# A change to a kernel

A Trainium2 kernel in raw Bass. Each change is traced through the code before it is run; then its result is given, and at the end why.

## The inputs

From the reference program:

~~~python
kernel_name = 'mk_seq_postln_d1_jaxref_r4_906d6c'
~~~

The reference program's inputs, by name, type and shape:

~~~text
L0_attn_x: float32 [8, 512, 256]
L0_attn_W_in: float32 [256, 768]
L0_attn_b_in: float32 [768]
L0_attn_short_w: float32 [768, 3]
L0_attn_short_b: float32 [768]
L0_attn_W1: float32 [3, 64]
L0_attn_b1: float32 [64]
L0_attn_f1: float32 [64]
L0_attn_W2: float32 [64, 64]
L0_attn_b2: float32 [64]
L0_attn_f2: float32 [64]
L0_attn_W3: float32 [64, 256]
L0_attn_b3: float32 [256]
L0_attn_filter_bias: float32 [256]
L0_attn_W_out: float32 [256, 256]
L0_attn_b_out: float32 [256]
L0_ffn_gate_w: float32 [16, 256]
L0_ffn_w1: float32 [16, 128, 256]
L0_ffn_w3: float32 [16, 128, 256]
L0_ffn_w2: float32 [16, 256, 128]
L0_ffn_sw1: float32 [128, 256]
L0_ffn_sw3: float32 [128, 256]
L0_ffn_sw2: float32 [256, 128]
~~~

## The kernel

This version passes the check below. Parts that the changes do not touch are left out, as marked.

~~~python
from contextlib import ExitStack
import numpy as np
import concourse.bass as bass
from concourse import mybir
F32 = mybir.dt.float32
F32R = mybir.dt.float32r
I32 = mybir.dt.int32
U32 = mybir.dt.uint32
ALU = mybir.AluOpType
ACT = mybir.ActivationFunctionType
AXX = mybir.AxisListType.X
P = 128
B, L, D = 8, 512, 256
TT = L // P
DC = D // P
UC = 3 * DC
NF = L // 2 // P
HF = 64
E, TOPK, HID = 16, 4, 128
PARTS = TOPK + 1
NTOK = B * L
ROW = D + 2
UNROLL = 8
AT_H, AT_A, AT_Y = 2, 4, 5
PAIRS = UNROLL // 2
RING = 2 * UNROLL
# ... lines 27 to 33 left out
TFULL = (CUTS[0] * L * TOPK - E * (P - 1)) // P // UNROLL
GTILE = [CUTS[1] * L * TOPK // P // UNROLL * UNROLL]
GTILE.append(NTILE - GTILE[0])
SPARE = NTILE - B * L * TOPK // P
REGION = B * L + P
NROWS = E * REGION + SPARE * P
SEG = NCLASS * E
W13, W2 = E * DC * 2 * HID, E * D
# ... lines 42 to 47 stand in the diff
PI2_HI, PI2_MID, PI2_LO = 6.28125, 0.0019350051879882812, 3.019916050561733e-07
PI_MAX = 3.1415925
def shape_constants():
    n = np.concatenate([np.arange(0, L, 2), np.arange(1, L, 2)])
# ... lines 52 to 83 left out
def after(eng, sem, value):
    if not isinstance(value, int) or value > 0:
        eng.wait_ge(sem, value)
# ... lines 87 to 90 left out
def build(nc, io, out):
    ctx = ExitStack()
    with ctx:
        def sb(name, shape, dt=F32):
            return ctx.enter_context(nc.sbuf_tensor(name, shape, dt))
        def sem(name):
            return ctx.enter_context(nc.semaphore(name))
        rows_d = nc.dram_tensor("expert_rows", [NROWS, ROW], F32, kind="Internal").ap()
        parts_d = nc.dram_tensor("token_parts", [NTOK * PARTS + NPAD, D], F32, kind="Internal").ap()
        w_out = sb("w_out", [P, DC, D])
# ... lines 101 to 106 stand in the diff
        fpar = sb("fpar", [HF, 4])
        bout = sb("bout", [P, D])
        ident = sb("ident", [P, P])
        tri = sb("tri", [P, P])
# ... lines 111 to 113 left out
        dest = sb("dest", [P, TT * TOPK], I32)
# ... lines 115 to 131 left out
        row = sb("row", [P, TT, TOPK, ROW])
        x1T = sb("x1T", [P, DC, L])
# ... lines 134 to 146 left out
        aT = sb("aT", [P, L])
# ... lines 148 to 168 left out
        tab_row = bout[0:1, 0:NTILE].bitcast(I32)
        tab_e = sb("tab_e", [1, 2 * AT_Y + NTILE + 2 * UNROLL], I32)
        pad_row = sb("pad_row", [1, E], I32)
# ... lines 172 to 180 stand in the diff
            w_in_lo = ab_("w_in_lo", [P, DC, 3 * D], F32R)
            xT_hi = ab_("xT_hi", [P, DC, L], F32R)
            xT = as_read("xT", [P, DC, L])
            xT_lo = ab_("xT_lo", [P, DC, L], F32R)
            spec = ab_("spec", [P, NF, 2, 2 * D])
            even = ab_("even", [P, NF, 2 * D])
            V = ab_("V", [P, 2, 2 * D])
# ... lines 188 to 218 stand in the diff
                             "ld_ffn", "ld_moe", "ld_route", "ld_dump"))
        ld_xT, ld_xhi, pool_xlo = sem("ld_xT"), sem("ld_xhi"), sem("pool_xlo")
        first_hi, first_lo = sem("first_hi"), sem("first_lo")
        ld_xtok = sem("ld_xtok")
        ln_bn, ln_mv, ln_var, ln_sd, ln_rstd, ln_nmr = (
            sem(n) for n in ("ln_bn", "ln_mv", "ln_var", "ln_sd", "ln_rstd", "ln_nmr"))
        k_mm, k_arg, k_sin, k_filt, k_fwd, k_even, k_sum, zeroed = (
            sem(n) for n in ("k_mm", "k_arg", "k_sin", "k_filt", "k_fwd", "k_even", "k_sum", "zeroed"))
        pe_u, pe_fwd, pe_y, pe_x1T, pe_gate, pe_h, pe_zT, pe_o, pe_sh, pe_rank = (
            sem(n) for n in ("pe_u", "pe_fwd", "pe_y", "pe_x1T", "pe_gate", "pe_h", "pe_zT", "pe_o",
                             "pe_sh", "pe_rank"))
        act_u, act_s, act_even, act_x1T, act_exp, act_silu, act_zT, act_x1, act_row = (
            sem(n) for n in ("act_u", "act_s", "act_even", "act_x1T", "act_exp", "act_silu", "act_zT", "act_x1", "act_row"))
        dve_V, dve_mul, dve_prod, dve_Y, dve_conv, dve_z, dve_y, dve_lg, dve_aT, dve_top, dve_r, dve_acc, dve_slot, dve_row = (
            sem(n) for n in ("dve_V", "dve_mul", "dve_prod", "dve_Y", "dve_conv", "dve_z", "dve_y", "dve_lg", "dve_aT", "dve_top",
# ... lines 234 to 240 stand in the diff
        t_xT, t_h, t_aT, t_y = (sem(n) for n in ("t_xT", "t_h", "t_aT", "t_y"))
# ... lines 242 to 248 stand in the diff
        end_mv, end_var, end_root, end_nmr = (sem(n) for n in ("end_mv", "end_var", "end_root", "end_nmr"))
        end_ld = [sem(f"end_ld{t}") for t in range(TT)]
        pe_sum, act_sum = sem("pe_sum"), sem("act_sum")
        ARG_N, TOP_N, SLOT_N = 7, 2 * TT + 4, 5
        TAB_AT = ((0, 3, 7, 11), (17, 22, 26, 30))
        ZEROED = 8 + UC
        BATCH_ROWS = 16 * TT * TOPK
# ... lines 256 to 288 left out
        def has_next(i):
            return not (isinstance(i, int) and i >= B - 1)
        def two_next(i):
            return not (isinstance(i, int) and i >= B - 2)
        def is_end(i):
            return isinstance(i, int) and i == B - 1
        def has_this(i):
            return not (isinstance(i, int) and i == B)
        def x1_bank(i, c):
            return c if is_end(i) else 6 + c
# ... lines 299 to 305 stand in the diff
                    turn(g, j, q, h, *b)
                    if b:
                        last(*b, 2 * j)
# ... lines 309 to 340 left out
        def _(sp):
# ... lines 342 to 371 left out
            def body(i, q, h):
# ... lines 373 to 376 left out
                if isinstance(i, int) and i == LAST_B + 1:
# ... lines 378 to 381 left out
                    for n in range(NPART):
                        sp.dma_start(w13_lo[:, n * PART:(n + 1) * PART].bitcast(F32).rearrange("p (e c n) -> p e c n", e=k, c=DC),
                                     io["w13"][n * k:(n + 1) * k].rearrange("e (c p) n -> p e c n", p=P)).then_inc(ld_w13[n], 16)
                    sp.wait_ge(pe_fwd, 2 * NF * B)
                    sp.wait_ge(dve_Y, 2 * NF * B)
                    sp.dma_start(w2_lo[:, :].bitcast(F32).rearrange("p (e d) -> p e d", e=E),
                                 io["w2"].rearrange("e h d -> h e d")).then_inc(ld_w2, 16)
                    table_row(0)
                if has_next(i):
                    sp.wait_ge(dve_r, 2 * (i + 1))
# ... lines 392 to 396 left out
            sp.wait_ge(scattered, BATCH_ROWS * CUTS[0])
            sp.wait_ge(tab_ready, 32)
            sp.wait_ge(dve_r, 2 * B)
            first_row, pad_at, calls = [], [], []
            def turn(g, j, q, h, *b):
                if not back(g, j, q, h, 0):
# ... lines 403 to 409 stand in the diff
                    first_row[:] = load_several(sp, tab_row[0:1, bass.ds(g * UNROLL, UNROLL)], UNROLL,
                                                f"row{len(calls)}", NROWS - P)
                after(sp, t_a, 2 * (g * PAIRS + j + 1) - RING)
                for u in (2 * j, 2 * j + 1):
                    sp.dma_start(xt[:, q * UNROLL + u, :], rows_d[bass.ds(first_row[u], P), :]).then_inc(ld_xt[q * UNROLL + u], 16)
                if isinstance(g, int) and 3 <= g < 3 + SPREAD:
# ... lines 416 to 459 left out
        def _(pool):
# ... lines 461 to 485 left out
            def body(i, q, h):
                if is0(i):
                    pool.dma_start(w13_hi[:, :].rearrange("p (e c n) -> p e c n", e=E, c=DC),
                                   io["w13"].rearrange("e (c p) n -> p e c n", p=P)).then_inc(ld_moe, 16)
                    pool.dma_start(w2_hi[:, :].rearrange("p (e d) -> p e d", e=E),
                                   io["w2"].rearrange("e h d -> h e d")).then_inc(ld_moe, 16)
# ... lines 492 to 499 left out
                if not is0(i):
                    pool.wait_ge(dve_slot, SLOT_N * i)
                    pool.wait_ge(dve_row, 3 * i)
                    late = isinstance(i, int) and i >= B - 1
# ... lines 504 to 506 left out
                    for n in range(TT * TOPK):
                        if late and n % TOPK == 0:
                            pool.wait_ge(act_row, TT * (i - 1) + n // TOPK + 1)
                        scatter(n, 1 - q, row_of(i - 1))
# ... lines 511 to 517 stand in the diff
                if pair:
                    _, v, q_, _, k = pair
                    pool.wait_ge(t_goes, k + 1)
                    pool.wait_ge(t_yc, k + 1)
                    pool.sem_inc(pool_seen, 1)
                    for u in (2 * v, 2 * v + 1):
                        pool.indirect_dma_start(
                            out=parts_d,
                            out_offset=bass.IndirectOffsetOnAxis(ap=goes[:, q_ * UNROLL + u:q_ * UNROLL + u + 1].bitcast(U32), axis=0),
                            in_=ty[:, u, :], in_offset=None
# ... lines 528 to 544 left out
        def _(pe_e):
            te_ = nc.tensor
            def forward(f, src, done, i=0):
                for s in range(2):
# ... lines 549 to 551 left out
                    for part in range(2):
                        for t in range(2):
                            mm = te_.matmul(ps[:, part * D:(part + 1) * D],
# ... lines 555 to 557 left out
            def project_u(i, pieces=range(UC)):
                for n in pieces:
# ... lines 560 to 570 left out
                    for c in range(DC):
                        for part, (w, x) in enumerate(((w_in_hi, xT_hi), (w_in_lo, xT_hi), (w_in_hi, xT_lo))):
                            mm = te_.matmul(bank[n % 2][:, :], w[:, c, m * P:(m + 1) * P], x[:, c, :],
                                            start=(c == 0 and part == 0), stop=(c == DC - 1 and part == 2))
                    mm.then_inc(pe_u, 1)
            def first_piece(m):
                for part, (w, x) in enumerate(((w_in_hi, xT_hi), (w_in_lo, xT_hi), (w_in_hi, xT_lo))):
                    pe_e.wait_ge(first_lo if part else first_hi, (2 + DC, DC, DC + 1)[part])
                    for c in range(DC):
                        mm = te_.matmul(bank[0][:, :], w[:, c, m * P:(m + 1) * P], x[:, c, :],
                                        start=(c + part == 0), stop=(c == DC - 1 and part == 2))
                mm.then_inc(pe_u, 1)
            def transpose_z(i):
# ... lines 584 to 587 left out
                for t in range(TT):
                    at = t // 2 + (t % 2) * 2 * P
                    for c in range(DC):
                        mm = te_.transpose(bank[zT_bank(i) + t // 2][:, (t % 2) * D + c * P:(t % 2) * D + (c + 1) * P],
# ... lines 592 to 594 left out
            def project_out(i):
                pe_e.wait_ge(dve_y, DC * (i + 1))
                for t in range(TT):
                    for c in range(DC):
                        mm = te_.matmul(bank[4 + t // 2][:, (t % 2) * D:(t % 2 + 1) * D],
                                        yx[:, c, t * P:(t + 1) * P], w_out[:, c, :],
                                        start=(c == 0), stop=(c == DC - 1))
                    if t % 2:
                        mm.then_inc(pe_o, 1)
            pe_e.wait_ge(ld_net, 16 * 3)
            te_.matmul(bank[4][0:HF, :], fw1, pe, start=True, stop=True).then_inc(k_mm, 1)
# ... lines 606 to 608 left out
            te_.matmul(bank[5][0:HF, :], fw2, h1T, start=True, stop=True).then_inc(k_mm, 1)
# ... lines 610 to 613 left out
            for t in range(TT):
                at = t // 2 + (t % 2) * 2 * P
                mm = te_.matmul(bank[2 + t // 2][:, (t % 2) * D:(t % 2 + 1) * D], h2T[:, at:at + 2 * P - 1:2],
                                fw3, start=True, stop=True)
                if t % 2:
                    mm.then_inc(k_mm, 1)
# ... lines 620 to 630 left out
            def body(i, q, h):
                if has_this(i):
                    pe_e.wait_ge(act_zT, 2 * (i + 1))
                    after(pe_e, dve_aT, i - 1)
                    for f in range(NF):
                        if is0(i):
                            pe_e.wait_ge(k_sum, 2 * (f + 1))
# ... lines 638 to 643 stand in the diff
                        gates(i)
                if has_this(i):
                    after(pe_e, dve_r, 2 * i)
                    for f in range(NF):
                        pe_e.wait_ge(dve_Y, 2 * (NF * i + f + 1))
                        for c in range(DC):
                            for s in range(2):
                                for part in range(2):
                                    mm = te_.matmul(bank[4 + c][:, s * 2 * P:(s + 1) * 2 * P],
                                                    Y[:, f, s, part * D + c * P:part * D + (c + 1) * P],
                                                    inv[:, part * NF + f, s * 2 * P:(s + 1) * 2 * P],
                                                    start=(f + s + part == 0), stop=(f == NF - 1 and s + part == 2))
                            if f == NF - 1:
                                mm.then_inc(pe_y, 1)
                if is_end(i):
                    ranks(i, 6)
                    project_out(i)
# ... lines 661 to 669 stand in the diff
                if has_next(i):
                    transpose_z(i + 1)
                if has_this(i) and not is_end(i):
                    project_out(i)
# ... lines 674 to 679 stand in the diff
                    pe_e.wait_ge(dve_acc, 2 * (i - 1))
                elif has_this(i):
                    pe_e.wait_ge(dve_V, 2 * NF * (i + 1))
                else:
                    pe_e.wait_ge(dve_slot, SLOT_N * (i - 1))
                for c in range(DC):
                    for t in range(TT):
                        mm = te_.transpose(bank[x1_bank(i, c)][:, t * P:(t + 1) * P],
                                           x1[1 - q][:, t, c * P:(c + 1) * P], ident[:, :])
                    mm.then_inc(pe_x1T, 1)
            def gates(i, to=0):
                pe_e.wait_ge(act_x1T, 2 * i)
                if has_next(i):
                    pe_e.wait_ge(act_u, UC * (i + 2))
                    after(pe_e, dve_acc, 2 * (i - 1))
                for t in range(TT):
                    for c in range(DC):
                        mm = te_.matmul(bank[to][:, t * E:(t + 1) * E], x1T[:, c, t * P:(t + 1) * P],
                                        gate[:, c, :], start=(c == 0), stop=(c == DC - 1))
                mm.then_inc(pe_gate, 1)
# ... lines 700 to 713 stand in the diff
            def ranks(i, to):
                pe_e.wait_ge(dve_top, TOP_N * i)
                if has_next(i):
                    pe_e.wait_ge(act_zT, 2 * (i + 2))
                for s in range(TT + 1):
                    at = TT - s
                    mm = te_.matmul(bank[to][:, 0:(TT + 1) * E], (ones if s else tri)[:, :],
                                    maskp[:, at:at + TT + 1, :].rearrange("p t e -> p (t e)"),
                                    start=(s == 0), stop=(s == TT))
                mm.then_inc(pe_rank, 1)
# ... lines 724 to 730 stand in the diff
                te_.matmul(ps, x_hi, w_lo, start=False, stop=False)
                return te_.matmul(ps, x_lo, w_hi, start=False, stop=last)
            expert, calls, summed = [], [], []
            def load_experts(g):
                calls.append(g)
                n = 2 * (PAIRS - AT_H + AT_Y)
                expert[:] = load_several(pe_e, tab_e[0:1, bass.ds(g * UNROLL, n)], n, f"expert{len(calls)}", E - 1)
            def turn(g, j, q, h, *b):
# ... lines 739 to 741 left out
                if pair:
                    _, v, _, _, k = pair
                    if isinstance(k, int) and k == 0:
                        pe_e.wait_ge(dve_slot, SLOT_N * B)
# ... lines 746 to 748 left out
                    for a in range(2):
                        mm = te_.transpose(bank[4 + v % 2][:, a * P:(a + 1) * P], ta[:, v % 2, a, :], ident[:, :])
                    mm.then_inc(t_aT, 1)
                pair = back(g, j, q, h, AT_H)
# ... lines 753 to 760 stand in the diff
                        for c in range(DC):
                            at = bass.ds(e * (DC * 2 * HID) + c * 2 * HID, 2 * HID)
                            mm = products((w13_hi[:, at], w13_lo[:, at]),
# ... lines 764 to 774 stand in the diff
                        for c in range(DC):
                            mm = te_.transpose(bank[j % 2][:, (a * DC + c) * P:(a * DC + c + 1) * P], xt[:, at, c * P:(c + 1) * P],
                                               ident[:, :])
                    mm.then_inc(t_xT, 1)
                pair = back(g, j, q, h, AT_Y)
                if pair:
                    _, v, _, _, k = pair
                    if isinstance(k, int) and k == 0:
                        pe_e.wait_ge(dve_acc, 2 * B)
                    pe_e.wait_ge(t_alo, k + 1)
                    for a in range(2):
                        at = bass.ds(expert[2 * j + a] * D, D)
                        mm = products((w2_hi[:, at], w2_lo[:, at]), (taT_hi[:, v % 2, a, :], taT_lo[:, v % 2, a, :]),
                                      bank[6 + v % 2][:, a * D:(a + 1) * D], True, True)
                    mm.then_inc(t_y, 1)
# ... lines 790 to 792 left out
            def sum_one(b, t):
# ... lines 794 to 802 left out
                for k in range(PARTS):
                    mm = te_.matmul(bank[4 + t // 2][:, 0:D], ident[:, :], part[k], start=(k == 0), stop=(k == PARTS - 1))
                mm.then_inc(pe_sum, 1)
# ... lines 806 to 814 left out
        def _(act):
            sc = nc.scalar
# ... lines 817 to 829 left out
            def short_conv(i, q):
                def first_tap(n):
# ... lines 832 to 840 left out
                    sc.activation(dst, up[n][:, 0:L], ACT.Identity, bias=s_b[:, m:m + 1],
                                  scale=tap(0, m)).then_inc(act_s, 1)
# ... lines 843 to 855 left out
            def x0_taps(i):
                after(act, dve_prod, 2 * NF * i)
                for n in range(VC, UC):
                    sc.activation(prodA[:, n - VC, :], up[n][:, 1:L + 1], ACT.Identity, scale=tap(1, ORDER[n])).then_inc(act_tap, 1)
                act.wait_ge(act_s, UC * (i + 1))
                for n in range(VC, UC):
                    act.wait_ge(act_tap, 2 * DC * i + n - VC + 1)
                    sc.activation(up[n][:, 2:], up[n][:, 2:], ACT.Identity, scale=tap(2, ORDER[n])).then_inc(act_tap, 1)
            def store_acc(i, q):
                act.wait_ge(dve_acc, 2 * (i + 1))
                sc.dma_start(parts_d[bass.ds(i * L * PARTS, L * PARTS), :].rearrange("(t p k) d -> p t k d", p=P, k=PARTS)[:, :, TOPK, :],
                             acc[:, :, :]).then_inc(stored[q], 16)
            def copy_zT(i):
                after(act, pe_fwd, 2 * NF * i)
                for h in range(2):
                    act.wait_ge(pe_zT, 2 * i + h + 1)
                    sc.copy(zt[:, 2 * h:2 * h + 2, :].rearrange("p t d -> p (t d)"), bank[zT_bank(i) + h][:, :]).then_inc(act_zT, 1)
            def copy_even(n, f, src, done):
                act.wait_ge(src, 2 * (NF * n + f) + 1)
                after(act, dve_V, 2 * (NF * (n - 1) + f + 1))
                sc.copy(even[:, f, :], bank[SUMS[f][0]][:, :]).then_inc(done, 1)
# ... lines 877 to 881 left out
            def body(i, q, h):
                if has_this(i):
                    copy_even(i, 0, pe_fwd, act_even)
                if not is0(i):
                    act.wait_ge(ln_nmr, i)
                    after(act, dve_acc, 2 * (i - 2))
                    for t in range(TT):
                        sc.activation(x1[1 - q][:, t, :], r[:, t, :], ACT.Identity, bias=nmr[:, t:t + 1],
                                      scale=rstd[:, t:t + 1]).then_inc(act_x1, 1)
                if has_this(i):
                    copy_even(i, 1, pe_fwd, act_even)
                if has_this(i) and not (is0(i) or is1(i)):
# ... lines 894 to 920 stand in the diff
                    fill_rows(i - 1, 1 - q)
# ... lines 922 to 936 stand in the diff
            def turn(g, j, q, h, *b):
                pair = back(g, j, q, h, AT_A)
                if pair:
                    _, v, _, _, k = pair
                    act.wait_ge(t_aT, k + 1)
                    sc.copy(taT_hi[:, v % 2, :, :].rearrange("p a t -> p (a t)"), bank[4 + v % 2][:, 0:2 * P]).then_inc(t_ahi, 1)
                pair = back(g, j, q, h, AT_H)
                if pair:
                    _, v, _, _, k = pair
                    act.wait_ge(t_h, k + 1)
                    sc.activation(tsl[:, v % 2, :, :], bank[2 + v % 2][:, :].rearrange("p (a n) -> p a n", a=2)[:, :, 0:HID],
                                  ACT.Silu).then_inc(t_sl, 1)
                if b and j == 1:
                    copy_sum(b[0], b[1], 1)
                pair = back(g, j, q, h, 0)
                if pair:
# ... lines 953 to 958 stand in the diff
                    sc.copy(goes[:, at:at + 2], xt[:, at:at + 2, D + 1].bitcast(I32)).then_inc(t_goes, 1)
                pair = back(g, j, q, h, AT_Y)
                if pair:
                    g_, v, _, _, k = pair
                    act.wait_ge(t_y, k + 1)
                    for u in (2 * v, 2 * v + 1):
                        after(act, res_out[u], 16 * g_)
                    sc.copy(ty[:, 2 * v:2 * v + 2, :].rearrange("p a d -> p (a d)"), bank[6 + v % 2][:, :]).then_inc(t_yc, 1)
            def copy_sum(b, q, t):
                act.wait_ge(pe_sum, pe_sums(b, t))
                sc.copy(s1[q][:, t, :], bank[4 + t // 2][:, 0:D]).then_inc(act_sum, 1)
            def finish(b, q, h, half):
# ... lines 971 to 973 left out
                for t in range(half * END_HALF, (half + 1) * END_HALF):
                    sc.activation(ob[q][:, t, :], s1[q][:, t, :], ACT.Identity, bias=nmr[:, t:t + 1],
                                  scale=rstd[:, t:t + 1]).then_inc(act_x1, 1)
            def store(b, q):
                act.wait_ge(act_x1, TT * (B + b + 1))
                sc.dma_start(out[bass.ds(b, 1)].rearrange("o (t p) d -> p (o t) d", p=P), ob[q]).then_inc(stored[q], 16)
# ... lines 980 to 988 left out
            def end():
# ... lines 990 to 997 left out
                for n in range(END_HALF):
                    sc.activation(ob[q][:, n, :], s1[q][:, n, :], ACT.Identity, bias=nmr[:, n:n + 1],
                                  scale=rstd[:, n:n + 1]).then_inc(act_x1, 1)
# ... lines 1001 to 1004 left out
                sc.activation(ob[q][:, t, :], s1[q][:, t, :], ACT.Identity, bias=nmr[:, t:t + 1],
                              scale=rstd[:, t:t + 1]).then_inc(act_x1, 1)
            tiles(act, turn, 2, None, last, end)
        @block.vector
        def _(dve):
# ... lines 1010 to 1097 left out
            def product(i, f):
# ... lines 1099 to 1107 left out
                ve.tensor_tensor(prodA[:, :, :], V[:, :, :], spec[:, f, :, :], ALU.mult).then_inc(dve_mul, 1)
                ve.tensor_tensor(split(prodB[:, :, :]), split(V[:, :, :]), split(spec[:, f, :, :])[:, :, ::-1, :],
                                 ALU.mult).then_inc(dve_mul, 1)
# ... lines 1111 to 1118 left out
            def body(i, q, h):
# ... lines 1120 to 1128 left out
                if is_end(i):
                    top(i)
                if has_this(i):
                    after(dve, pe_o, 2 * i)
                    for c in range(DC):
                        dve.wait_ge(pe_y, DC * i + c + 1)
                        dve.wait_ge(pool_conv, 2 * DC * (i + 1))
                        ve.scalar_tensor_tensor(yx[:, c, :].rearrange("p (m s) -> p m s", s=2),
                                                bank[4 + c][:, :].rearrange("p (s m) -> p m s", s=2), f_bias[:, c:c + 1],
                                                x0[q][:, c, :].rearrange("p (m s) -> p m s", s=2),
# ... lines 1139 to 1168 stand in the diff
                    top(i)
                    gated(i)
                residual(i)
                if not is0(i):
                    add_shared(i, q, h)
                norm_scales(i)
                if not is0(i):
                    slots(i, q, h, 6)
                    end_rows(i - 1)
            def low13(n):
                if n % (PART // LOW) == 0:
                    dve.wait_ge(ld_w13[n // (PART // LOW)], 16)
                at = slice(n * LOW, (n + 1) * LOW)
                ve.tensor_tensor(w13_lo[:, at], w13_lo[:, at].bitcast(F32), w13_hi[:, at].bitcast(F32),
                                 ALU.subtract).then_inc(lo_made, 1)
            def low2(n):
                if n == 0:
                    dve.wait_ge(ld_w2, 16)
                at = slice(n * LOW, (n + 1) * LOW)
                ve.tensor_tensor(w2_lo[:, at], w2_lo[:, at].bitcast(F32), w2_hi[:, at].bitcast(F32),
                                 ALU.subtract).then_inc(lo_made, 1)
            def logits(i, at=0):
                lgt = bank[at][:, 0:TT * E].rearrange("p (t e) -> p t e", e=E)
                dve.wait_ge(pe_gate, i)
                ve.tensor_reduce(out=lmax[:, :], in_=lgt, axis=AXX, op=ALU.max).then_inc(dve_lg, 1)
                dve.wait_ge(dve_lg, 2 * i - 1)
                ve.tensor_tensor(lg[:, :, :], lgt, lmax[:, :].unsqueeze(2).broadcast_to([P, TT, E]),
                                 ALU.subtract).then_inc(dve_lg, 1)
            def top(i):
                n0 = TOP_N * (i - 1)
                dve.wait_ge(act_exp, i)
                dve.sem_inc(dve_seen, 1)
                for t in range(TT):
                    ve.max(m8[:, t, :], ex[:, t, :]).then_inc(dve_top, 1)
                dve.wait_ge(dve_top, n0 + TT)
                ve.tensor_reduce(out=den[:, :], in_=m8[:, :, 0:TOPK], axis=AXX, op=ALU.add).then_inc(dve_top, 1)
                for t in range(TT):
                    ve.max_index(i8[:, t, :], m8[:, t, :], ex[:, t, :]).then_inc(dve_top, 1)
                dve.wait_ge(dve_top, n0 + 2 * TT + 1)
                ve.reciprocal(rden[:, :], den[:, :]).then_inc(dve_top, 1)
                ve.tensor_tensor(onehot[:, :, :, :],
                                 eidx[:, :].unsqueeze(1).unsqueeze(1).broadcast_to([P, TT, TOPK, E]),
                                 i8[:, :, 0:TOPK].unsqueeze(3).broadcast_to([P, TT, TOPK, E]),
                                 ALU.is_equal).then_inc(dve_top, 1)
                dve.wait_ge(dve_top, n0 + 2 * TT + 3)
                after(dve, pe_rank, i - 1)
                ve.tensor_reduce(out=maskp[:, TT:2 * TT, :], in_=onehot[:, :, :, :].rearrange("p t k e -> p t e k"),
# ... lines 1216 to 1222 stand in the diff
                    dve.wait_ge(pe_sh, 2 * (i - 1) + a + 1)
                    ve.tensor_tensor(acc[:, 2 * a:2 * a + 2, :], bank[at + a][:, :].rearrange("p (t d) -> p t d", d=D),
                                     x1[1 - q][:, 2 * a:2 * a + 2, :], ALU.add).then_inc(dve_acc, 1)
            def slots(i, q, h, at):
                n0 = SLOT_N * (i - 1)
                rank = bank[at][:, 0:(TT + 1) * E].rearrange("p (t e) -> p t e", e=E)
                dve.wait_ge(pe_rank, i)
                ve.tensor_tensor(slot_e[:, :, :], rank[:, 0:TT, :], base[:, :].unsqueeze(1).broadcast_to([P, TT, E]),
                                 ALU.add).then_inc(dve_slot, 1)
                dve.wait_ge(dve_slot, n0 + 1)
                ve.tensor_tensor(base[:, :], base[:, :], rank[:, TT, :], ALU.add).then_inc(dve_slot, 1)
                ve.tensor_tensor(onehot[:, :, :, :], onehot[:, :, :, :],
                                 slot_e[:, :, :].unsqueeze(2).broadcast_to([P, TT, TOPK, E]), ALU.mult).then_inc(dve_slot, 1)
                dve.wait_ge(dve_slot, n0 + 3)
                ve.tensor_reduce(out=slot_f[:, :], in_=onehot[:, :, :, :].rearrange("p t k e -> p (t k) e"),
                                 axis=AXX, op=ALU.add).then_inc(dve_slot, 1)
                dve.wait_ge(dve_slot, n0 + 4)
                ve.tensor_copy(slot[1 - q][:, :], slot_f[:, :]).then_inc(dve_slot, 1)
                if not isinstance(i, int) and q == 0:
                    ve.tensor_copy(cuts[:, 0:2, :], cuts[:, 2:3, :].broadcast_to([P, 2, E])).then_inc(cut_made, 1)
                    dve.wait_ge(cut_made, 2 * h - 3)
                    dve.wait_ge(dve_slot, n0 + 2)
# ... lines 1245 to 1247 left out
            def residual(i):
                after(dve, act_x1, TT * i)
                dve.wait_ge(pool_xb, i + 1)
                for a in range(2):
                    dve.wait_ge(pe_o, 2 * i + a + 1)
                    ve.tensor_tensor(r[:, 2 * a:2 * a + 2, :].rearrange("p t d -> p (t d)"), bank[4 + a][:, :],
                                     xtok[:, 2 * a:2 * a + 2, :].rearrange("p t d -> p (t d)"), ALU.add).then_inc(dve_r, 1)
                dve.wait_ge(dve_r, 2 * (i + 1))
                for t in range(TT):
                    norm_stats(r, t)
# ... lines 1258 to 1264 stand in the diff
                               ).then_inc(dve_row, 1)
                dve.wait_ge(dve_row, 3 * i + 2)
                ve.tensor_scalar(dest[:, :], dest[:, :], L * PARTS, None, ALU.add).then_inc(dve_row, 1)
            def table(g, parts=range(4)):
# ... lines 1269 to 1304 left out
            def turn(g, j, q, h, *b):
# ... lines 1306 to 1315 left out
                if pair:
                    _, v, q_, _, k = pair
                    dve.wait_ge(t_sl, k + 1)
                    for a in range(2):
                        ve.scalar_tensor_tensor(ta[:, v % 2, a, :], bank[2 + v % 2][:, (2 * a + 1) * HID:(2 * a + 2) * HID],
                                                xt[:, q_ * UNROLL + 2 * v + a, D:D + 1], tsl[:, v % 2, a, :],
                                                ALU.mult, ALU.mult).then_inc(t_a, 1)
                pair = back(g, j, q, h, 0)
                if pair:
                    _, v, _, _, k = pair
                    dve.wait_ge(t_xhi, k + 1)
# ... lines 1327 to 1332 stand in the diff
                else:
                    dve.wait_ge(ld_last[t], 16 * (b + 1))
                dve.wait_ge(act_x1, TT * (B + b - 1))
                n = dve_adds(b, t)
                dst, src = s1[q][:, t, :], yb_end[t] if is_last(b) else yb[t]
                fifth = acc[:, t, :] if is_last(b) else src[:, TOPK * D:PARTS * D]
                ve.tensor_tensor(src[:, 0:2 * D], src[:, 0:2 * D], src[:, 2 * D:4 * D], ALU.add).then_inc(f_add, 1)
                dve.wait_ge(f_add, n + 1)
                ve.tensor_tensor(dst, src[:, 0:D], src[:, D:2 * D], ALU.add).then_inc(f_add, 1)
# ... lines 1342 to 1348 left out
            def norm_end(b):
                dve.wait_ge(f_root, b + 1)
                ve.scalar_tensor_tensor(nmr[:, :], msum[:, :], -0.5, rstd[:, :], ALU.mult, ALU.mult).then_inc(ln_nmr, 1)
            def half_var(half):
# ... lines 1353 to 1359 left out
                ve.tensor_tensor(mdiff[:, at], mdiff[:, at], mdiff[:, at], ALU.mult).then_inc(end_mv, 1)
                dve.wait_ge(end_mv, n + 3)
                ve.tensor_scalar(var[:, at], var[:, at], 1.0 / D, EPS, ALU.mult, ALU.add).then_inc(end_mv, 1)
                dve.wait_ge(end_mv, n + 5)
                ve.scalar_tensor_tensor(var[:, at], mdiff[:, at], 0.25, var[:, at], ALU.mult, ALU.add).then_inc(end_var, 1)
            def half_end(half):
                at = slice(half * END_HALF, (half + 1) * END_HALF)
                dve.wait_ge(end_root, half + 1)
                ve.scalar_tensor_tensor(nmr[:, at], msum[:, at], -0.5, rstd[:, at], ALU.mult, ALU.mult).then_inc(end_nmr, 1)
# ... lines 1369 to 1429 left out
~~~

## The check

Each version is built for the chip and then run in the instruction-level simulator with its race detector on. The run must end, and the outputs must be finite and agree with the reference within bounds. A version can fail by a data race, a semaphore race, a deadlock, NaN or inf, wrong values, a read of memory that it has not written, or a refusal by the build. The simulator fills memory that was never written with NaN and refuses most reads of bytes that still belong to an earlier tile.

## Change 1, to the kernel above

~~~diff
--- before.py
+++ after.py
@@ -42,6 +42,10 @@
 NPART = 4
 PART = W13 // NPART
 LOW = 1024
+PIECE = 512
+LOW_BANKS = (0, 1, 5, 4, 5, 0, 1, 4)
+GAP = 48
+LOW_PE = W13 - len(LOW_BANKS) * PIECE
 NPAD = (E + SPARE) * P
 EPS = 1e-5
 ROUND = 1.5 * 2.0 ** 23
@@ -101,6 +105,10 @@
         gate = sb("gate", [P, DC, E])
         sw13 = sb("sw13", [P, DC, 2 * HID])
         sw2 = sb("sw2", [P, D])
+        def as_read(name, shape, dt=F32):
+            with nc.sbuf_tensor(name, shape, dt) as place:
+                return place
+        end_parts = as_read("end_parts", [P, TT * TOPK * D])
         w13_hi = sb("w13_hi", [P, W13], F32R)
         w2_hi = sb("w2_hi", [P, W2], F32R)
         chan = sb("chan", [P, 5 * UC + DC])
@@ -172,9 +180,6 @@
         with ExitStack() as half:
             def ab_(name, shape, dt=F32):
                 return half.enter_context(nc.sbuf_tensor(name, shape, dt))
-            def as_read(name, shape):
-                with nc.sbuf_tensor(name, shape, F32) as place:
-                    return place
             up = [ab_(f"up{q}", [P, L + 2]) for q in range(UC)]
             w_in_hi = ab_("w_in_hi", [P, DC, 3 * D], F32R)
             w_in = as_read("w_in", [P, DC, 3 * D])
@@ -188,31 +193,36 @@
             x1c = ab_("x1c", [P, DC, L])
             vc = ab_("vc", [P, DC, L])
             zt = ab_("zt", [P, TT, D])
+            x0 = [ab_("x0_0", [P, DC, L])]
+            row_end = ab_("row_end", [P, TT * TOPK * (ROW - D)])
             prodA = ab_("prodA", [P, 2, 2 * D])
             prodB = ab_("prodB", [P, 2, 2 * D])
-            x0 = [ab_(f"x0_{q}", [P, DC, L]) for q in range(2)]
+            x0.append(ab_("x0_1", [P, DC, L]))
             Y = ab_("Y", [P, NF, 2, 2 * D])
             mats = ab_("mats", [P, TT + 2 * NF, L])
             fwd, inv = mats[:, 0:TT, :], mats[:, TT:, :]
             yx = ab_("yx", [P, DC, L])
         w13_lo = sb("w13_lo", [P, W13], F32R)
         w2_lo = sb("w2_lo", [P, W2], F32R)
-        xt = sb("xt", [P, RING, ROW])
+        gap = sb("gap", [P, GAP])
+        row_last = sb("row_last", [P, TT, TOPK, ROW])
         goes = sb("goes", [P, RING], I32)
+        aT_last = as_read("aT_last", [P, L])
         ty = sb("ty", [P, UNROLL, D])
         ta = sb("ta", [P, 2, 2, HID])
+        minus = as_read("minus", [P, P], F32R)
         tsl = sb("tsl", [P, 2, 2, HID])
         xtT_hi = sb("xtT_hi", [P, 2, 2, DC, P], F32R)
         xtT_lo = sb("xtT_lo", [P, 2, 2, DC, P], F32R)
         taT_hi = sb("taT_hi", [P, 2, 2, P], F32R)
         taT_lo = sb("taT_lo", [P, 2, 2, P], F32R)
-        row_last = sb("row_last", [P, TT, TOPK, ROW])
+        xt = sb("xt", [P, RING, ROW])
         later = row_last[:, :, :, :].rearrange("p t k r -> p (t k r)")
         ob = [later[:, 0:TT * D].rearrange("p (t d) -> p t d", d=D), xtok[:, :, :]]
         more_parts = later[:, TT * D:(TT + PARTS) * D]
         yb = [early[:, t * PARTS * D:(t + 1) * PARTS * D] for t in range(TT - 1)] + [more_parts]
         s1 = [r, x1[0]]
-        yb_end = [w13_hi[:, t * TOPK * D:(t + 1) * TOPK * D].bitcast(F32) for t in range(TT)]
+        yb_end = [end_parts[:, t * TOPK * D:(t + 1) * TOPK * D] for t in range(TT)]
         bank = [ctx.enter_context(nc.psum_tensor(f"bank{q}", [P, 512], F32)) for q in range(8)]
         ld_net, ld_net2, ld_decay, ld_ident, ld_win, ld_chan, ld_fwd, ld_inv, ld_out, ld_ffn, ld_moe, ld_route, ld_dump = (
             sem(n) for n in ("ld_net", "ld_net2", "ld_decay", "ld_ident", "ld_win", "ld_chan", "ld_fwd", "ld_inv", "ld_out",
@@ -234,7 +244,7 @@
                              "dve_r", "dve_acc", "dve_slot", "dve_row"))
         pool_xb, pool_conv, pool_seen, dve_seen = (sem(n) for n in ("pool_xb", "pool_conv", "pool_seen", "dve_seen"))
         act_tap = sem("act_tap")
-        scattered = sem("scattered")
+        scattered, scattered_last = sem("scattered"), sem("scattered_last")
         stored = [sem(f"stored{q}") for q in range(2)]
         cut_made, tabled, padded, tab_made, tab_ready = sem("cut_made"), sem("tabled"), sem("padded"), sem("tab_made"), sem("tab_ready")
         ld_xt = [sem(f"ld_xt{q}") for q in range(RING)]
@@ -242,7 +252,7 @@
         t_xhi, t_xlo, t_sl, t_a, t_ahi, t_alo, t_yc, t_goes = (
             sem(n) for n in ("t_xhi", "t_xlo", "t_sl", "t_a", "t_ahi", "t_alo", "t_yc", "t_goes"))
         ld_w13 = [sem(f"ld_w13_{n}") for n in range(NPART)]
-        ld_w2, lo_made = sem("ld_w2"), sem("lo_made")
+        ld_w2, lo_made, minus_made, pe_low, act_low = (sem(n) for n in ("ld_w2", "lo_made", "minus_made", "pe_low", "act_low"))
         res_out = [sem(f"res_out{u}") for u in range(UNROLL)]
         ld_last = [sem(f"ld_last{t}") for t in range(TT)]
         f_add, f_root, f_ob, end_stored = (sem(n) for n in ("f_add", "f_root", "f_ob", "end_stored"))
@@ -299,7 +309,15 @@
         def zT_bank(i):
             return 4 if is0(i) else 6
         def row_of(i):
-            return row_last if isinstance(i, int) and i == B - 1 else row
+            return row_last if isinstance(i, int) and i == B - 2 else row
+        def rows_gone(i):
+            return BATCH_ROWS * (B - 2 if is_end(i) else i)
+        def aT_of(i):
+            return aT_last if is_end(i) else aT
+        def h_bank(i):
+            return 6 if is_end(i) else 2
+        def piece(n):
+            return slice(LOW_PE + n * PIECE, LOW_PE + (n + 1) * PIECE)
         def tiles(eng, turn, first, between=None, last=None, end=None):
             def group(g, q, h, *b):
                 for j in range(PAIRS):
@@ -403,7 +421,8 @@
                     return
                 if j == 0:
                     if isinstance(g, int) and g == TFULL:
-                        sp.wait_ge(scattered, BATCH_ROWS * B)
+                        sp.wait_ge(scattered, BATCH_ROWS * (B - 1))
+                        sp.wait_ge(scattered_last, BATCH_ROWS)
                         sp.wait_ge(padded, 16 * E)
                         sp.wait_ge(tab_ready, 64)
                     calls.append(g)
@@ -511,7 +530,7 @@
             def scatter(n, q, src):
                 pool.indirect_dma_start(
                     out=rows_d, out_offset=bass.IndirectOffsetOnAxis(ap=slot[q][:, n:n + 1], axis=0),
-                    in_=src[:, n // TOPK, n % TOPK, :], in_offset=None).then_inc(scattered, 16)
+                    in_=src[:, n // TOPK, n % TOPK, :], in_offset=None).then_inc(scattered_last if src is row_last else scattered, 16)
             batches(pool, body, 3, B - 3)
             def turn(g, j, q, h, *b):
                 pair = back(g, j, q, h, AT_Y)
@@ -638,6 +657,12 @@
                         forward(f, zt, pe_fwd, i)
                 if has_next(i):
                     project_u(i + 1)
+                if not has_this(i):
+                    pe_e.wait_ge(ld_moe, 32)
+                    pe_e.wait_ge(minus_made, 1)
+                    pe_e.wait_ge(dve_r, 2 * B)
+                    for n in range(3):
+                        low_piece(n)
                 if not is0(i):
                     transpose_x1(i, q)
                     if is_end(i):
@@ -661,9 +686,17 @@
                     shared_in(i)
                 elif not has_this(i):
                     gates(i, 4)
-                    shared_out(i - 1)
                     shared_in(i)
+                    pe_e.wait_ge(act_low, 3)
                     ranks(i, 5)
+                    low_piece(3)
+                    pe_e.wait_ge(dve_slot, SLOT_N * (i - 1) + 2)
+                    low_piece(4)
+                    pe_e.wait_ge(dve_aT, i)
+                    shared_out(i - 1, 6)
+                    for n in range(5, len(LOW_BANKS)):
+                        pe_e.wait_ge(act_low, (1, 2, 4)[n - 5])
+                        low_piece(n)
                 elif not is0(i):
                     gates(i)
                     shared_in(i)
@@ -674,6 +707,11 @@
                 if not is0(i) and has_next(i):
                     shared_out(i)
                     ranks(i, 6)
+            def low_piece(n):
+                at = piece(n)
+                pe_e.wait_ge(ld_w13[at.start // PART], 16)
+                te_.matmul(bank[LOW_BANKS[n]][:, :], ident[:, :], w13_lo[:, at].bitcast(F32), start=True, stop=False)
+                te_.matmul(bank[LOW_BANKS[n]][:, :], minus[:, :], w13_hi[:, at], start=False, stop=True).then_inc(pe_low, 1)
             def transpose_x1(i, q):
                 pe_e.wait_ge(act_x1, TT * i)
                 if is_end(i):
@@ -700,14 +738,14 @@
             def shared_in(i):
                 for n in range(2):
                     for c in range(DC):
-                        mm = te_.matmul(bank[2 + n][:, :], sw13[:, c, n * HID:(n + 1) * HID], x1T[:, c, :],
+                        mm = te_.matmul(bank[h_bank(i - 1) + n][:, :], sw13[:, c, n * HID:(n + 1) * HID], x1T[:, c, :],
                                         start=(c == 0), stop=(c == DC - 1))
                 mm.then_inc(pe_h, 1)
             def shared_out(i, to=0):
                 pe_e.wait_ge(dve_aT, i)
                 pe_e.wait_ge(dve_lg, 2 * i)
                 for t in range(TT):
-                    mm = te_.matmul(bank[to + t // 2][:, (t % 2) * D:(t % 2 + 1) * D], aT[:, t * P:(t + 1) * P],
+                    mm = te_.matmul(bank[to + t // 2][:, (t % 2) * D:(t % 2 + 1) * D], aT_of(i - 1)[:, t * P:(t + 1) * P],
                                     sw2[:, :], start=True, stop=True)
                     if t % 2:
                         mm.then_inc(pe_sh, 1)
@@ -724,7 +762,6 @@
             batches(pe_e, body)
             pe_e.wait_ge(ld_moe, 32)
             pe_e.wait_ge(tab_ready, 32)
-            pe_e.wait_ge(dve_acc, 2 * (B - 1))
             def products(parts, x, ps, first, last):
                 (x_hi, x_lo), (w_hi, w_lo) = x, parts
                 te_.matmul(ps, x_hi, w_hi, start=first, stop=False)
@@ -753,8 +790,8 @@
                 if pair:
                     _, v, _, _, k = pair
                     if isinstance(k, int) and k == 0:
-                        shared_out(B, 6)
-                        pe_e.wait_ge(lo_made, (W13 + W2) // LOW)
+                        pe_e.wait_ge(lo_made, (LOW_PE + W2) // LOW)
+                        pe_e.wait_ge(act_low, len(LOW_BANKS))
                     pe_e.wait_ge(t_xlo, k + 1)
                     for a in range(2):
                         e = expert[2 * (j - AT_H + AT_Y) + a]
@@ -764,11 +801,16 @@
                                           (xtT_hi[:, v % 2, a, c, :], xtT_lo[:, v % 2, a, c, :]),
                                           bank[2 + v % 2][:, a * 2 * HID:(a + 1) * 2 * HID], c == 0, c == DC - 1)
                     mm.then_inc(t_h, 1)
+                    if isinstance(k, int) and k == 0:
+                        pe_e.wait_ge(dve_acc, 2 * (B - 1))
+                        shared_out(B, 6)
                 if b and j == 1:
                     pe_e.wait_ge(t_alo, back(g, j, q, h, AT_Y)[4] + 1)
                     sum_one(b[0], 1)
                 pair = back(g, j, q, h, 0)
                 if pair:
+                    if isinstance(g, int) and g == 0 and j < 2:
+                        pe_e.wait_ge(act_low, 6 + j)
                     for a in range(2):
                         at = q * UNROLL + 2 * j + a
                         pe_e.wait_ge(ld_xt[at], 16 * (h + 1))
@@ -894,27 +936,31 @@
                     store_acc(i - 2, q)
                 if has_next(i):
                     short_conv(i + 1, 1 - q)
-                if not has_this(i):
-                    fill_rows(i - 2, q, range(1, 2))
                 if not is0(i):
                     for c in range(DC):
                         act.wait_ge(pe_x1T, 2 * (i - 1) + c + 1)
                         sc.copy(x1T[:, c, :], bank[x1_bank(i, c)][:, :]).then_inc(act_x1T, 1)
                 if not has_this(i):
-                    silu(i - 2)
-                    fill_rows(i - 2, q, range(2, 3))
+                    copy_low(range(3))
                 if has_next(i):
                     x0_taps(i + 1)
                 if not is0(i):
                     act.wait_ge(dve_lg, 2 * i)
                     sc.activation(ex[:, :, :], lg[:, :, :], ACT.Exp).then_inc(act_exp, 1)
+                if is_end(i):
+                    act.wait_ge(pe_fwd, 2 * NF * B)
+                    act.wait_ge(dve_z, DC * B)
+                    act.wait_ge(dve_y, DC * (B - 1))
+                    fill_rows(i - 1, 1 - q)
+                    act.wait_ge(dve_y, DC * B)
+                    sc.activation(minus[:, :], ident[:, :], ACT.Identity, scale=-1.0).then_inc(minus_made, 1)
                 if not has_this(i):
-                    fill_rows(i - 2, q, range(3, TT))
-                    fill_rows(i - 1, 1 - q)
+                    silu(i - 2)
                 if not is0(i) and not is_end(i):
                     silu(i - 1)
                 if not has_this(i):
-                    store_acc(i - 2, q)
+                    fill_rows(i - 1, 1 - q)
+                    copy_low(range(3, len(LOW_BANKS)))
                 if has_next(i):
                     copy_zT(i + 1)
                 if not is0(i) and has_next(i):
@@ -922,15 +968,18 @@
                 if has_this(i):
                     act.wait_ge(ln_var, i + 1)
                     sc.activation(sd[:, :], var[:, :], ACT.Sqrt).then_inc(ln_sd, 1)
-                if is_end(i):
-                    fill_rows(i - 1, 1 - q, range(1))
             def silu(i):
                 act.wait_ge(pe_h, i + 1)
-                after(act, pe_sh, 2 * i)
-                sc.activation(aT[:, :], bank[2][:, :], ACT.Silu).then_inc(act_silu, 1)
+                if not is_end(i):
+                    after(act, pe_sh, 2 * i)
+                sc.activation(aT_of(i)[:, :], bank[h_bank(i)][:, :], ACT.Silu).then_inc(act_silu, 1)
+            def copy_low(pieces):
+                for n in pieces:
+                    act.wait_ge(pe_low, n + 1)
+                    sc.copy(w13_lo[:, piece(n)], bank[LOW_BANKS[n]][:, :]).then_inc(act_low, 1)
             def fill_rows(i, q, ts=range(TT)):
                 if row_of(i) is row:
-                    after(act, scattered, BATCH_ROWS * i)
+                    after(act, scattered, rows_gone(i))
                 for t in ts:
                     sc.copy(row_of(i)[:, t, :, 0:D], x1[q][:, t:t + 1, :].broadcast_to([P, TOPK, D])).then_inc(act_row, 1)
             batches(act, body)
@@ -953,6 +1002,8 @@
                     g_, v, _, _, k = pair
                     act.wait_ge(t_xT, k + 1)
                     sc.copy(xtT_hi[:, v % 2, :, :, :].rearrange("p a c t -> p (a c t)"), bank[v % 2][:, :]).then_inc(t_xhi, 1)
+                    if isinstance(k, int) and k == 1:
+                        store_acc(B - 2, (B - 2) % 2)
                     for u in (2 * v, 2 * v + 1):
                         after(act, res_out[u], 16 * (g_ - 1))
                     at = q * UNROLL + 2 * v
@@ -1139,30 +1190,27 @@
                                                 ALU.add, ALU.mult).then_inc(dve_y, 1)
                 if is_end(i):
                     slots(i, q, h, 6)
+                    end_rows(i - 1)
                     residual(i)
-                    end_rows(i - 1)
                     norm_scales(i)
                     dve.wait_ge(cut_made, 5)
                     table(0)
                     dve.wait_ge(ld_moe, 32)
                     low13(0)
-                    low13(1)
                     return
                 if not has_this(i):
+                    logits(i, 4)
+                    low13(1)
+                    top(i)
                     gated(i - 1)
-                    low13(2)
-                    logits(i, 4)
-                    low13(3)
-                    top(i)
-                    add_shared(i - 1, 1 - q, h - 1 if q == 0 else h)
+                    dve.wait_ge(scattered, rows_gone(i - 1))
                     slots(i, q, h, 5)
                     end_rows(i - 1)
-                    for n in range(4, W13 // LOW):
+                    gated(i)
+                    for n in range(2, LOW_PE // LOW):
                         low13(n)
-                    gated(i)
                     for n in range(W2 // LOW):
                         low2(n)
-                    add_shared(i, q, h, 6)
                     return
                 if not is0(i):
                     logits(i)
@@ -1216,7 +1264,7 @@
                                  axis=AXX, op=ALU.add).then_inc(dve_top, 1)
             def gated(i):
                 dve.wait_ge(act_silu, i)
-                ve.tensor_tensor(aT[:, :], bank[3][:, :], aT[:, :], ALU.mult).then_inc(dve_aT, 1)
+                ve.tensor_tensor(aT_of(i - 1)[:, :], bank[h_bank(i - 1) + 1][:, :], aT_of(i - 1)[:, :], ALU.mult).then_inc(dve_aT, 1)
             def add_shared(i, q, h, at=0):
                 after(dve, stored[q], 16 * h)
                 for a in range(2):
@@ -1258,7 +1306,7 @@
                 norm_var(i)
             def end_rows(i):
                 if row_of(i) is row:
-                    after(dve, scattered, BATCH_ROWS * i)
+                    after(dve, scattered, rows_gone(i))
                 ve.tensor_tensor(row_of(i)[:, :, :, D], m8[:, :, 0:TOPK], rden[:, :].unsqueeze(2).broadcast_to([P, TT, TOPK]),
                                  ALU.mult).then_inc(dve_row, 1)
                 ve.tensor_copy(row_of(i)[:, :, :, D + 1].bitcast(I32), dest[:, :].rearrange("p (t k) -> p t k", k=TOPK)
@@ -1327,6 +1375,9 @@
                     ve.tensor_tensor(xtT_lo[:, v % 2, :, :, :].rearrange("p a c t -> p (a c t)"), bank[v % 2][:, :],
                                      xtT_hi[:, v % 2, :, :, :].rearrange("p a c t -> p (a c t)").bitcast(F32), ALU.subtract
                                      ).then_inc(t_xlo, 1)
+                    if isinstance(k, int) and k in (0, 2):
+                        b = B - 1 + k // 2
+                        add_shared(b, b % 2, b // 2, 6)
             def sum_parts(b, q, t):
                 if is_last(b):
                     dve.wait_ge(end_ld[t], 16)
~~~

### Trace

1. Hunks in order.
- Constants: 8 pieces of 512 columns, LOW_PE = 8192 − 4096 = 4096, and a 48-word `gap`.
- `as_read` moves up; `end_parts` sits at the start of `w13_hi`.
- Overlay order: `row_end` is added, `x0_1` moves, `row_last` comes after `gap`, `xt` goes last, and `aT_last` and `minus` are placed without keeping space.
- Semaphores added: `scattered_last`, `minus_made`, `pe_low`, `act_low`.
- `row_of` gives `row_last` to batch 6 (it was batch 7); helpers `rows_gone`, `aT_of`, `h_bank`, `piece` appear.
- SP and Pool: the scatter count is split in two.
- PE: low pieces at i=8, `shared_out(7)` to banks 6/7, `shared_out(8)` after the first `t_h`.
- ACT: row fills, silu and `store_acc(6)` are reordered; `copy_low` is new.
- DVE: `end_rows` goes earlier, fewer `low13`, `add_shared` at k=0 and k=2 of the tiles.

2. Layout, in 4-byte words from the start of the shared half. Six `up` of 514 words come to 3084, or 3120 if each is padded to 32 bytes. With padding: w_in_hi 3120, w_in_lo 4656, xT_hi 6192, xT_lo 7216, spec 8240, even 10288, V 11312, x1c 12336, vc 13360, zt 14384, x0_0 15408, row_end 16432, prodA 16464, prodB 17488, x0_1 18512, Y 19536, mats 21584, yx 25680 to 26704.
Second use: w13_lo 0, w2_lo 8192, gap 12288, row_last 12336 to 16464, goes 16464, aT_last and ty 16480, ta 18528, minus and tsl 19040, xtT_hi 19552, xtT_lo 20576, taT 21600, xt 22624 to 26752.
So `row_last` covers exactly x1c, vc, zt, x0_0 and row_end. Growth is 48 words over the old 26704, too small for a space sum.

3. Is x1c/vc/zt/x0_0 dead when batch 6 is filled at i=7? ACT waits `pe_fwd` 32 (the forward reads of zt), `dve_z` 16, and `dve_y` 14 (x0_0 served batch 6; batch 7 reads x0_1). DVE writes columns D and D+1 in `end_rows(6)` after its own batch-7 `dve_y` operations, which wait on `pe_y`, itself behind `dve_Y` and the forward. These bytes are free. All 258 columns get written: ACT 0..255, DVE 256 and 257.

4. `minus` (19040..19168) lies in x0_1, read last by `dve_y` 16; ACT waits `dve_y, DC * B` first. PE waits `minus_made` 1. `tsl` overwrites it only after `t_h` 1, behind every low piece on PE, whose matmuls complete in order as the Trainium skill's TensorE page states. `aT_last` lies in prodA; `silu(7)` follows that same `dve_y` 16 wait, which implies the products and `pool_conv`. `ty` overwrites it after `t_y` 1, later on PE than `shared_out(8)`. Both closed.

5. `xt` now covers fwd, inv and yx. SP waits `dve_r, 2 * B`, which needs `pe_o` 16, so yx and inv have been read. That line still stands.

6. Row counts. Batch 7 uses `row` again: `rows_gone(7)` = 256·6 = 1536. `scattered` can hold at most batches 0 to 5 until ACT and DVE pass that wait, so batch 7's increments cannot supply it. Final totals are 1792 on `scattered` and 256 on `scattered_last`, matching the SP lines at TFULL. For `BATCH_ROWS * CUTS[0]` the value of CUTS is left out; up to 6 it names batches 0 to 5. Pool's `act_row` waits are 25..28 at i=7 and 29..32 at i=8; ACT fills in that order. `slot[1]` is rewritten by `slots(8)` only after the new DVE wait for 1536, which includes batch 5's scatters from it.

7. PE at i=8, bank by bank. Pieces 0, 1, 2 go to banks 0, 1, 5. Bank 0 held gates(7); `dve_r` 16 comes after `top(7)` on DVE, hence after the logits. Bank 1 held x1T, which PE saw copied before gates(7). Bank 5 was read by `residual(7)`: `dve_r` 16.
transpose_x1(8) writes banks 6/7 after `dve_slot` 35. gates(8) writes bank 4, free by `dve_r` 16. shared_in(8) uses `h_bank(7)` = 6, free by `act_x1T` 16. ranks(8,5) waits `act_low` 3, so piece 2 is out of bank 5. Piece 3 takes bank 4 after `dve_top` 8·TOP_N, past logits(8). Piece 4 takes bank 5 after `dve_slot` 37, and slots' first two operations are the rank readers. `shared_out(7,6)` waits `dve_aT` 8, so silu(7) and gated(8) have left banks 6 and 7. Pieces 5, 6, 7 wait `act_low` 1, 2, 4, whose pieces 0, 1, 3 held banks 0, 1, 4. Every reuse has its wait; the PSUM page calls for guarding by bank, and that holds.

8. Does the i=8 order close on itself? ACT: x1 normalisation, x1T copies, copies 0..2, exp, silu(6), silu(7), fill(7), copies 3..7. DVE: logits, low13(1), top, gated(7), wait 1536, slots, end_rows, gated(8), low work. Exp needs `dve_lg` 16 from logits; top needs exp; ranks needs top; slots needs ranks; gated(8) needs silu(7), which needs `pe_h` 8, issued before ranks. Fill(7) needs scatters issued at i=6. No cycle. At i=7 ACT waits `dve_y` 16 before its Sqrt; DVE reaches it without that Sqrt, and `end_rows(6)` now precedes `residual`, so Pool's wait `dve_row` 21 needs no later Pool result from residual.

9. Tile phase. PE transposes to banks 0 and 1 wait `act_low` 6 and 7 (pieces 5 and 6). Turn 2 runs H for k=0 after `act_low` 8 and `lo_made` 8; DVE makes 4 low13 plus 4 low2 = 8. DVE at k=0: add_shared(7,1,3,6) needs `stored[1]` 48 (batches 1, 3, 5) and `pe_sh` 14, issued at i=8; it reads x1[0], batch 6. ACT at k=1 stores batch 6 after `dve_acc` 14. PE then waits `dve_acc` 14 and issues shared_out(8,6). DVE at k=2: add_shared(8,0,4,6) needs `stored[0]` 64 (0, 2, 4, 6) and `pe_sh` 16. PE issues it in turn 2 before the k=2 transposes, so no loop. Banks 6/7 take `t_y` after `dve_acc` 16; bank 4 takes aT after `act_low` 8. The reassigned `b` in DVE's `turn` is the function's last statement, so nothing reads it after.

10. Values and legality. Piece n is ident·w13 in fp32 minus w13_hi through an F32R −1 matrix: the same remainder as the DVE subtraction, assuming the fp32 pass keeps w13, which a comparison bound tolerates. Output is 512 fp32, one bank; the first matmul starts the group and nothing else opens in that bank. ACT writes F32R to w13_lo after `pe_low`, so the raw bytes have been read. Columns 4096 and up belong to loads 2 and 3: piece 0 gives 4096//2048 = 2, piece 7 gives 7680//2048 = 3.

11. Left out: the loads into `early` and `more_parts`, which may reuse `row` and do reuse `row_last`. SP waits for both counters at TFULL, before any later load on that queue.

12. No fault was found in the printed lines. The riskiest access is the batch-6 fill of `row_last` over live conv buffers, closed by `act.wait_ge(dve_z, DC * B)` with the `pe_fwd` and `dve_y` waits beside it. The remaining doubt lies in left-out waits on `scattered` and the value of CUTS. The forecast is a pass.

Verdict before the run: it passes the check (chance of passing: 77 in 100).

### Result

The version passed the check. It also gave the right result on a Trainium2 chip.

## Why change 1 passed

A near version failed with a data race:

~~~text
RaceCondition: Single-core race (core 0)
WRITE(slot1) without proper synchronization with prior op READ(slot1) that updates scattered to 1296, but this WRITE only waited on scattered >= 1280.
Prior Instruction I-1559 :  PL DMACopy out=[dt.float32@expert_rows_set:[[258, 69632], [1, 258]]] in=[dt.float32@row_set:[[4128, 128], [1, 258]], dt.uint32@slot1_set:[[16, 128], [1, 1]], R[Pool_last_index_1557]] queue=qPoolDynamic mode=Copy oob_is_err=True cce_op=AluOpType.bypass single_packet=False ant_dge_precooked=False  update:S[scattered]+=16
[cut]
~~~

From that version to this one:

~~~diff
--- before.py
+++ after.py
@@ -1204,4 +1204,5 @@
                     top(i)
                     gated(i - 1)
+                    dve.wait_ge(scattered, rows_gone(i - 1))
                     slots(i, q, h, 5)
                     end_rows(i - 1)
~~~

The tightest place is the rewrite of `slot[1]` at i = 8, where `slots(8)` ends in `ve.tensor_copy(slot[1 - q][:, :], slot_f[:, :])`. Pool's 16 indirect scatters of batch 5 read the same tensor as their offsets. Each adds 16 to `scattered`, so that batch takes the count from 1280 to 1536.

Before this change `end_rows(6)` at i = 7 waited `BATCH_ROWS * i` = 1536 on DVE, since batch 6 still used `row`; that ordered the later write. Now `row_of(6)` is `row_last`, so `end_rows(6)` does not wait on `scattered`. DVE's last such wait is then `end_rows(5)`, with `rows_gone(5)` = 1280. The 1536 wait in `end_rows(7)` comes after `slots(8, ...)`.

The added `dve.wait_ge(scattered, rows_gone(i - 1))`, with `rows_gone(7)` = 256 · 6 = 1536, closes the gap. The near version lacks only that line. Its message fits: a write of `slot1` that only waited on `scattered >= 1280`, against a `PL DMACopy` that updates the count to 1296, the first scatter of batch 5.

The rule comes from the code and the message: a write to an offset tensor must be ordered after the completion of the scatters that read it, here by a wait for their count.

The trace in hindsight. The forecast was right. Step 6 decided it: "`slot[1]` is rewritten by `slots(8)` only after the new DVE wait for 1536", which is the line the near version drops. It did not add that the old 1536 wait in `end_rows(6)` vanishes once batch 6 moves to `row_last`. Step 12 put the top risk at the batch-6 fill, while the near run shows the `slot[1]` rewrite was the exposed one. Step 3 leans partly on left-out readers of the old buffers, steps 6 and 11 on the value of CUTS and unseen loads, and step 10 guessed that the bound tolerates the PE remainder. The pass settles these for the simulator, and the correct chip result agrees on the values.

To carry over. When a buffer is moved so that a semaphore wait guarding it drops out, list what else that wait ordered on the same engine, such as the rewrite of an offset tensor that earlier scatters still read, and check that a wait with the same count still precedes each.
